# A change to a kernel

A Trainium2 kernel in raw Bass. Each change is traced through the code before it is run; then its result is given, and at the end why.

## The reference

~~~python
import numpy as np
import jax
import jax.numpy as jnp
def _softmax(x, axis=-1):
    return jax.nn.softmax(x, axis=axis)
def _gelu(x):
    return jax.nn.gelu(x, approximate=True)
def _silu(x):
    return jax.nn.silu(x)
def _sigmoid(x):
    return jax.nn.sigmoid(x)
def _layernorm(x, axis=-1, eps=1e-05):
    m = jnp.mean(x, axis=axis, keepdims=True)
    v = jnp.var(x, axis=axis, keepdims=True)
    return (x - m) / jnp.sqrt(v + eps)
def _scatter_add(tgt, idx, src, axis=0):
    return tgt.at[idx].add(src)
def _segment_sum(src, seg, n):
    return jax.ops.segment_sum(src, seg, n)
kernel_name = 'mk_gnn_preln_d2_gnn_r8_e1ab3c'
def setup_inputs(seed: int=0):
    np.random.seed(seed)
    _w = jnp.asarray
    def _rec_inputs():
        import jax
        import jax.numpy as jnp
        _gk = jax.random.key(seed)
        x = -0.0009044 + 1 * jax.random.normal(jax.random.fold_in(_gk, 1), (12500, 32), jnp.float32)
        src = jax.random.randint(jax.random.fold_in(_gk, 2), (200000,), 0, 12500, jnp.int32)
        dst = jnp.minimum((12500 * jax.random.uniform(jax.random.fold_in(_gk, 3), (200000,)) ** 2.0).astype(jnp.int32), 99999)
        _o = jnp.argsort(dst, stable=True)
        src = src[_o]
        dst = dst[_o]
        edge_attr_16 = 0.000254156 + 0.999948 * jax.random.normal(jax.random.fold_in(_gk, 11), (200000, 16), jnp.float32)
        return (x, src, dst, edge_attr_16)
    x, src, dst, edge_attr_16 = _rec_inputs()
    def _L0_gnn_setup():
        import jax, jax.numpy as jnp
        import numpy as np
        N_NODES = 6250
        N_EDGES = 100000
        NODE_D, EDGE_D = (32, 16)
        FLOW_IN, FLOW_H, FLOW_OUT = (2 * NODE_D + EDGE_D, 64, 64)
        NODE_H, NODE_OUT = (64, 32)
        def _mlp(h, W1, b1, W2, b2):
            h = jax.nn.relu(h @ W1 + b1)
            return h @ W2 + b2
        key = jax.random.key(seed)
        ks = jax.random.split(key, 8)
        return {'x': jax.random.normal(ks[0], (N_NODES, NODE_D), dtype=jnp.float32), 'edge_index': jax.random.randint(ks[1], (2, N_EDGES), 0, N_NODES, dtype=jnp.int64), 'edge_attr': jax.random.normal(ks[2], (N_EDGES, EDGE_D), dtype=jnp.float32), 'Wf1': jax.random.normal(ks[3], (FLOW_IN, FLOW_H), dtype=jnp.float32) * (1.0 / np.sqrt(FLOW_IN)), 'bf1': jnp.zeros((FLOW_H,), dtype=jnp.float32), 'Wf2': jax.random.normal(ks[4], (FLOW_H, FLOW_OUT), dtype=jnp.float32) * (1.0 / np.sqrt(FLOW_H)), 'bf2': jnp.zeros((FLOW_OUT,), dtype=jnp.float32), 'Wn1': jax.random.normal(ks[5], (FLOW_OUT, NODE_H), dtype=jnp.float32) * (1.0 / np.sqrt(FLOW_OUT)), 'bn1': jnp.zeros((NODE_H,), dtype=jnp.float32), 'Wn2': jax.random.normal(ks[6], (NODE_H, NODE_OUT), dtype=jnp.float32) * (1.0 / np.sqrt(NODE_H)), 'bn2': jnp.zeros((NODE_OUT,), dtype=jnp.float32)}
    _L0_gnn_all = _L0_gnn_setup()
    _L0_gnn_in = {k: v for k, v in _L0_gnn_all.items() if k in ('Wf1', 'bf1', 'Wf2', 'bf2', 'Wn1', 'bn1', 'Wn2', 'bn2')}
    del _L0_gnn_all
    def _L1_gnn_setup():
        import jax, jax.numpy as jnp
        import numpy as np
        N_NODES = 12500
        N_EDGES = 250000
        D_FEAT = 32
        key = jax.random.key(seed)
        k1, k2 = jax.random.split(key)
        x = jax.random.normal(k1, (N_NODES, D_FEAT), dtype=jnp.float32)
        edge_index = jax.random.randint(k2, (2, N_EDGES), 0, N_NODES, dtype=jnp.int64)
        return {'x': x, 'edge_index': edge_index}
    _L1_gnn_all = _L1_gnn_setup()
    _L1_gnn_in = {k: v for k, v in _L1_gnn_all.items() if k in ()}
    del _L1_gnn_all
    return {'x': x, 'src': src, 'dst': dst, 'edge_attr_16': edge_attr_16, 'L0_gnn_Wf1': _L0_gnn_in['Wf1'], 'L0_gnn_bf1': _L0_gnn_in['bf1'], 'L0_gnn_Wf2': _L0_gnn_in['Wf2'], 'L0_gnn_bf2': _L0_gnn_in['bf2'], 'L0_gnn_Wn1': _L0_gnn_in['Wn1'], 'L0_gnn_bn1': _L0_gnn_in['bn1'], 'L0_gnn_Wn2': _L0_gnn_in['Wn2'], 'L0_gnn_bn2': _L0_gnn_in['bn2']}
def reference(x, src, dst, edge_attr_16, L0_gnn_Wf1, L0_gnn_bf1, L0_gnn_Wf2, L0_gnn_bf2, L0_gnn_Wn1, L0_gnn_bn1, L0_gnn_Wn2, L0_gnn_bn2):
    import jax
    import jax.numpy as jnp
    def _L0_gnn_ref(x, edge_index, edge_attr, Wf1, bf1, Wf2, bf2, Wn1, bn1, Wn2, bn2):
        import jax, jax.numpy as jnp
        import numpy as np
        N_NODES = 6250
        N_EDGES = 100000
        NODE_D, EDGE_D = (32, 16)
        FLOW_IN, FLOW_H, FLOW_OUT = (2 * NODE_D + EDGE_D, 64, 64)
        NODE_H, NODE_OUT = (64, 32)
        def _mlp(h, W1, b1, W2, b2):
            h = jax.nn.relu(h @ W1 + b1)
            return h @ W2 + b2
        past, future = (edge_index[0], edge_index[1])
        x_p = x[past]
        x_f = x[future]
        flow_fwd = jnp.concatenate([x_f, x_p, edge_attr], axis=1)
        flow_bwd = jnp.concatenate([x_p, x_f, edge_attr], axis=1)
        flow_total_in = jnp.concatenate([flow_fwd, flow_bwd], axis=0)
        flow_processed = _mlp(flow_total_in, Wf1, bf1, Wf2, bf2)
        dest = jnp.concatenate([future, past], axis=0)
        flow_total = jax.ops.segment_sum(flow_processed, dest, num_segments=x.shape[0])
        return _mlp(flow_total, Wn1, bn1, Wn2, bn2)
    def _L1_gnn_ref(x, edge_index):
        import jax, jax.numpy as jnp
        import numpy as np
        N_NODES = 12500
        N_EDGES = 250000
        D_FEAT = 32
        row, col = (edge_index[0], edge_index[1])
        messages = x[col]
        out = jax.ops.segment_sum(messages, row, num_segments=x.shape[0])
        return out
    edge_index = jnp.stack([src, dst])
    h = jnp.maximum(_layernorm(x, axis=-1), 0.0)
    x = x + _L0_gnn_ref(h, edge_index, edge_attr_16, L0_gnn_Wf1, L0_gnn_bf1, L0_gnn_Wf2, L0_gnn_bf2, L0_gnn_Wn1, L0_gnn_bn1, L0_gnn_Wn2, L0_gnn_bn2)
    h = jnp.maximum(_layernorm(x, axis=-1), 0.0)
    x = x + _L1_gnn_ref(h, edge_index)
    return x
_drawn_inputs = setup_inputs
def setup_inputs(seed=0):
    import zlib
    import numpy as np
    out = dict(_drawn_inputs(seed))
    spreads = {'L0_gnn_bf1': (0.0, 0.1),
     'L0_gnn_bf2': (0.0, 0.1),
     'L0_gnn_bn1': (0.0, 0.8),
     'L0_gnn_bn2': (0.0, 0.8)}
    factors = {}
    for name, (base, spread) in spreads.items():
        noise = np.random.default_rng([zlib.crc32(name.encode()), seed]).standard_normal(out[name].shape)
        drawn = base * np.exp(spread * noise) if base else spread * noise
        out[name] = jnp.asarray(drawn.astype(out[name].dtype))
    for name, factor in factors.items():
        out[name] = (out[name] * factor).astype(out[name].dtype)
    return out
~~~

## The kernel

This version passes the check below. Parts that the changes do not touch are left out, as marked.

~~~python
from contextlib import ExitStack
import concourse.bass as bass
from concourse import mybir
P = 128
F32 = mybir.dt.float32
BF16 = mybir.dt.bfloat16
I32 = mybir.dt.int32
U32 = mybir.dt.uint32
ALU = mybir.AluOpType
ACT = mybir.ActivationFunctionType
AX = mybir.AxisListType.X
N, D, E, EA, HID = 12500, 32, 200000, 16, 64
NB = -(-N // P)
U = 4
R = 4
NBP = -(-(NB + 1) // (2 * U)) * 2 * U
NG = NBP // U
W = U * R
NI = -(-(-(-E // P) + NB) // W)
J = NI * W
EP = (-(-E // P) + W) * P
NP, NC = 125, E // 125
REC = HID + 3
ACC = HID + 1
FAR = 32768
BIG = float(1 << 22)
JC = J // 4
DA, DB, HC = 13, 8, 800
EA_PARTS = 8
H3 = 3 * D
SW = 4
TW = -(-(-(-E // P)) // W)
RING = 16
RG = 8 * W
NTW = TW
# ... lines 36 to 38 left out
    def __init__(self, eng, sem, tick=None):
        self.eng, self.sem, self.n, self.base, self.tick = eng, sem, 0, 0, tick
    def link(self, ins):
        self.n += 1
        ins.then_inc(self.sem, 1)
        return self.n
    def wait(self, mark=None):
        self.eng.wait_ge(self.sem, self.base + (self.n if mark is None else mark))
        if self.tick is not None:
            self.eng.sem_inc(self.tick, 1)
    def step(self, ins):
        self.link(ins)
        self.wait()
def bcast(ap, n):
    return ap.unsqueeze(2).broadcast_to([ap.shape[0], ap.shape[1], n])
def bcast_mid(ap, n):
    return ap.unsqueeze(1).broadcast_to([ap.shape[0], n, ap.shape[1]])
def build(nc, x, sd, ea, w12_in, w3_in, wf2e_in, wn1_in, bn1_in, wn2_in, bn2_in, out):
    with ExitStack() as ctx:
        def sb(name, shape, dt=F32):
            return ctx.enter_context(nc.sbuf_tensor(name, shape, dt))
        def sem(name):
            return ctx.enter_context(nc.semaphore(name))
        def sems(name, n):
            return [sem(f"{name}{i}") for i in range(n)]
        def dram(name, shape, dt=F32):
            return nc.dram_tensor(name, shape, dt).ap()
# ... lines 66 to 70 left out
        records = dram("records", [EP, REC])
# ... lines 72 to 76 left out
        ident = sb("ident", [P, P])
        before = sb("before", [P, P])
# ... lines 79 to 94 left out
        w3 = sb("w3", [H3 + 1 + EA, P])
# ... lines 96 to 105 left out
        ring_flat = sb("ring", [P, RG * P])[:, :]
        ring = ring_flat.rearrange("p (t c) -> p t c", c=P)
        LN_ = NBP * D
# ... lines 109 to 129 left out
        A_, B_ = DA * HC // 2, DB * HC // 2
# ... lines 131 to 141 left out
        gs_row = raw[32:33, 0, :]
# ... lines 143 to 170 left out
        rec = sb("rec", [P, R, U, REC])
# ... lines 172 to 178 left out
        ohs = sb("ohs", [P, 2, U, NB], BF16)
        prod = sb("prod", [P, U, NB])
        pos = sb("pos", [P, R, U], I32)
        q_row = sb("q_row", [P, 2, NB])
        oht = sb("oht", [P, 2, U, P])
        oht_h = oht[:, 0, :, :].rearrange("p u n -> p (u n)").bitcast(BF16).rearrange("p (k u n) -> p k u n", k=2, u=U)
        cmb_all = sb("cmb", [P, R, U, P])
        cmb = cmb_all[0:H3 + 1 + EA, :, :, :]
        t2s = cmb_all[:, 0:2, :, :]
        before_b = ohd_h[:, :, :, :].rearrange("p k u n -> p (k u n)").bitcast(F32)
        hs, hT = (before_b[:, m * 2 * P:(m + 1) * 2 * P].rearrange("p (k n) -> p k n", k=2) for m in range(2))
        rf = sb("rf", [P, U, ACC])
        junk_d = ohd[:, :, :, :].rearrange("p k u n -> p (k u n)")[:, 0:NC // 2].bitcast(BF16)
        ge = oht[:, :, :, :].rearrange("p k u n -> p (k u n)")[0:NB, 0:J // 2].bitcast(BF16)
        s_oh = [ohd[:, 0, :, :], ohd[:, 1, :, :], oht[:, 0, :, :], oht[:, 1, :, :]]
        src_row = sb("src_row", [P, SW, W])
        didx = sb("didx", [P, SW, W, 2], I32)
        h2g = ring_flat[:, LN_:LN_ + RING * W * D].rearrange("p (t f) -> p t f", f=D)
        assert LN_ + RING * W * D <= RG * P
# ... lines 198 to 213 left out
        pb = [ctx.enter_context(nc.psum_tensor(f"bank{i}", [P, 512], F32)) for i in range(8)]
# ... lines 215 to 230 left out
        first_in, lt_ready, row_ps, row_ready, rows_in = sem("first_in"), sem("lt_ready"), sem("row_ps"), sem("row_ready"), sem("rows_in")
        start_ready = sem("start_ready")
        n_ready, tiles_ready, tend_ready = sem("n_ready"), sem("tiles_ready"), sem("tend_ready")
        ge_ready, sched_ps, sched_read, sched_done = sem("ge_ready"), sem("sched_ps"), sem("sched_read"), sem("sched_done")
        viol_ready, viol_in, flag_ready = sem("viol_ready"), sem("viol_in"), sem("flag_ready")
        fb_ld, fb_sc = sem("fb_ld"), sems("fb_sc", EA // 2 + 1)
        ld_sd, ld_ea, gat, sct = sems("ld_sd", R), sems("ld_ea", R), sems("gat", R), sems("sct", R)
        ohd_ready, ohs_ready, tp_ready, oht_ready = sem("ohd_ready"), sem("ohs_ready"), sem("tp_ready"), sem("oht_ready")
        q_ready, q_read, pos_ready = sem("q_ready"), sem("q_read"), sem("pos_ready")
        pre_ready, relu_ready, sum_ready, acc_done = sem("pre_ready"), sem("relu_ready"), sem("sum_ready"), sem("acc_done")
        pool_tick, act_tick, pe_tick, dve_tick = sem("pool_tick"), sem("act_tick"), sem("pe_tick"), sem("dve_tick")
        dve_d = sem("dve_d")
        ld_srec = sems("ld_srec", SW)
        src_row_copied = sem("src_row_copied")
        src_rows_ready, phot_ready = sem("src_rows_ready"), sem("phot_ready")
        pair_ready, soh_ready, ssum_ready, dve_s = sem("pair_ready"), sem("soh_ready"), sem("ssum_ready"), sem("dve_s")
        accs_ready, accT_ps, accT_ready = sem("accs_ready"), sem("accT_ps"), sem("accT_ready")
        wf2T_ps, wf2T_ready, wflow_ps, wflow_ready = sem("wf2T_ps"), sem("wf2T_ready"), sem("wflow_ps"), sem("wflow_ready")
        node_ps, node_ready = sem("node_ps"), sem("node_ready")
# ... lines 250 to 258 left out
        N_FULL = N // P
        N_TAIL = N - N_FULL * P
        def four(eng, row, j0, top):
            return nc.values_load_multi_w_load_instructions(
                row[0:1, bass.ds(j0, U)], engines=[eng.engine], min_val=0, max_val=top,
                skip_runtime_bounds_check_because="the schedule clamps it to this range")[1]
        def window_of(eng, row, j0, top):
            return nc.values_load_multi_w_load_instructions(
                row[0:1, bass.ds(j0, W)], engines=[eng.engine], min_val=0, max_val=top,
                skip_runtime_bounds_check_because="the schedule clamps it to this range")[1]
        def rounds(eng, body):
            body(0, True, False)
            with eng.Fori(1, NI - 1) as i:
                body(i, False, False)
            body(NI - 1, False, True)
        def rounds_of(eng, n, body):
            body(0, True, False)
            with eng.Fori(1, n - 1) as i:
                body(i, False, False)
            body(n - 1, False, True)
        def span(eng, a, b, body):
            if b - a == 1:
                body(a, False, False)
            else:
                with eng.Fori(a, b) as i:
                    body(i, False, False)
        def ea_part(c):
            n = EP // EA_PARTS
            return tuple(t[:, c * n:(c + 1) * n].rearrange("f (a e) -> f a e", e=n // 16) for t in (by_d_ea, ea))
        @block.sync
        def _(sp):
# ... lines 290 to 295 left out
            sp.dma_start(by_d_sd.rearrange("(p c) f -> p (c f)", p=EP // P), sd.rearrange("(p c) f -> p (c f)", p=EP // P)).then_inc(by_d_copied, 16)
            def store_t2(i, first, last):
                for k in range(2):
                    sp.wait_ge(t2s_ready, i * 2 + k + 1)
                    sp.dma_start(t2_rows[bass.ds((i * 2 + k) * (U * P), U * P), :].rearrange("(u p) f -> p u f", p=P),
                                 t2s[:, k, :, :]).then_inc(t2_written[k], 16)
# ... lines 302 to 306 left out
            def load_sources(i, m):
                sp.dma_start(sidx[:, m, :, :], by_d_sd[bass.ds(i * (W * P), W * P), :].rearrange("(t p) k -> p t k", p=P)).then_inc(ld_nat[m], 16)
            def load_edges(i, m, first, sources):
                if sources:
                    load_sources(i + 1, (m + 1) % 8)
                for r in range(R):
                    at = four(sp, e0[1], i * W + r * U, EP - W * P)
                    if not first:
                        sp.wait_ge(relu_ready, i * R + r + 1 - R)
                    for u in range(U):
                        sp.dma_start(rec_i[:, r, u, :], by_d_sd[bass.ds(at[u], P), :]).then_inc(ld_sd[r], 16)
                    for u in range(U):
                        sp.dma_start(cmb[H3 + 1:H3 + 1 + EA, r, u, :], by_d_ea[:, bass.ds(at[u], P)]).then_inc(ld_ea[r], 16)
# ... lines 320 to 336 left out
            def load_records(i, first, last):
                for w in range(SW):
                    at = nc.values_load_multi_w_load_instructions(
                        window[0:1, bass.ds(i * SW + w, 1)], engines=[sp.engine], min_val=0, max_val=EP - W * P,
                        skip_runtime_bounds_check_because="the schedule clamps it to this range")[1][0]
                    if not first:
                        sp.wait_ge(ssum_ready, (i * SW + w + 1) * R - SW * R)
                    sp.dma_start(srec[w], records[bass.ds(at, W * P), :].rearrange("(t p) c -> p t c", p=P)).then_inc(ld_srec[w], 16)
# ... lines 345 to 347 left out
            def load_dst(i, first, windows=SW):
                for w in range(windows):
                    if not first:
                        sp.wait_ge(gh[w], 16 * W * i)
                    sp.dma_start(didx[:, w, :, :], records[bass.ds((i * SW + w) * (W * P), W * P), HID + 1:REC].bitcast(I32)
                                 .rearrange("(t p) c -> p t c", p=P)).then_inc(ld_didx[w], 16)
# ... lines 354 to 364 left out
        FB_STEPS = 15
# ... lines 366 to 379 left out
            def count_below(c):
                cc = Chain(pool, fb_own2, pool_tick)
                cc.base = c * 3
                pool.dma_start(fb_sd, sd_cols[:, bass.ds(c, 1), :].rearrange("p a k -> p (a k)")).then_inc(fb_row_in, 16)
                pool.wait_ge(fb_row_in, 16 * (c + 1))
                pool.sem_inc(pool_tick, 1)
                cc.step(nc.gpsimd.tensor_copy(fb_dst, fb_sd[:, 1:2]))
                cc.step(nc.gpsimd.tensor_scalar(fb_lt[:, :], thr_row[0:NP, :], fb_dst[:, 0:1], None, ALU.is_gt))
                cc.step(nc.gpsimd.tensor_tensor(fb_cum, fb_cum, fb_lt[:, :], ALU.add))
# ... lines 389 to 395 left out
            def prefix_rows(p):
                c = Chain(pool, fb_own3, pool_tick)
                c.base = p
                c.step(nc.gpsimd.tensor_tensor(fb_pT[:, bass.ds(p + 1, 1)], fb_pT[:, bass.ds(p, 1)], fb_cT[:, bass.ds(p, 1)], ALU.add))
# ... lines 400 to 403 left out
            def prefix_blocks(b):
                c = Chain(pool, fb_own4, pool_tick)
                c.base = b
                c.step(nc.gpsimd.tensor_tensor(fb_brow[:, bass.ds(b + 1, 1)], fb_brow[:, bass.ds(b, 1)], fb_trow[:, bass.ds(b, 1)], ALU.add))
# ... lines 408 to 452 left out
        def _(pool):
# ... lines 454 to 485 left out
            with pool.Else():
                pool.sem_inc(pool_tick, 1)
            nc.gpsimd.memset(rec[:, :, :, HID:HID + 1], 1.0).then_inc(rearranged, 1)
            with nc.allow_non_contiguous_dma(reason="one index of each row"):
                pool.dma_start(first_i[:, :], by_d_sd[0:E, :].rearrange("(p c) k -> p c k", p=NP)[:, 0, 1:2]).then_inc(first_in, 16)
            pool.wait_ge(row_ready, 1)
            nc.gpsimd.indirect_dma_start(
                out=rows, out_offset=None, in_=by_d_sd[0:E, :].rearrange("(p c) k -> p (c k)", p=NP),
                in_offset=bass.IndirectOffsetOnAxis(ap=row_i[:, :].bitcast(U32), axis=0)).then_inc(rows_in, 16)
            for k in range(2):
                pool.wait_ge(t2_written[k], 16 * (NG // 2))
            pool.wait_ge(rearranged, 1)
            nc.gpsimd.memset(cmb[H3:H3 + 1, :, :, :], 1.0).then_inc(ones_set, 1)
            pool.wait_ge(gs_ready, 1)
            pool.wait_ge(lo_ready, 1)
            end = pool.to_reg(E - 1)
            def gather_t2(s, m, r):
                if r == 0:
                    pool.wait_ge(ld_nat[m], 16 * (s + 1))
                    pool.sem_inc(pool_tick, 1)
                for u in range(U):
                    nc.gpsimd.indirect_dma_start(
                        out=ring[:, m * W + r * U + u, :], out_offset=None, in_=t2_rows,
                        in_offset=bass.IndirectOffsetOnAxis(ap=sidx[:, m, r * U + u, 0:1].bitcast(U32), axis=0)).then_inc(gat[r], 16)
            def scatter_records(i, r):
                pool.wait_ge(pos_ready, i * R + r + 1)
                pool.sem_inc(pool_tick, 1)
                pool.wait_ge(relu_ready, i * R + r + 1)
                pool.sem_inc(pool_tick, 1)
                for u in range(U):
                    nc.gpsimd.indirect_dma_start(
                        out=records, out_offset=bass.IndirectOffsetOnAxis(ap=pos[:, r, u:u + 1].bitcast(U32), axis=0),
                        in_=rec[:, r, u, :], in_offset=None, bounds_check=end, oob_is_err=False).then_inc(sct[r], 16)
            def edges(s, gathers):
                for m in range(8):
                    for r in range(R):
                        m2, r2 = m + (r + 2) // R, (r + 2) % R
                        if m2 < gathers:
                            gather_t2(s + m2 // 8, m2 % 8, r2)
                        scatter_records(s * 8 + m, r)
            gather_t2(0, 0, 0)
            gather_t2(0, 0, 1)
# ... lines 528 to 530 left out
            edges(NTW // 8, NTW % 8)
            pool.wait_ge(pre_ready, NI * R)
            pool.wait_ge(sum_ready, NI * R)
            def src_one_hots(i, first, last):
                for w in range(SW):
                    pool.wait_ge(src_rows_ready, i * SW + w + 1)
                    pool.sem_inc(pool_tick, 1)
                    nc.gpsimd.tensor_copy(src_row[:, w, :], pairs[:, bass.ds((i * SW + w) * W, W), 0]).then_inc(src_row_copied, 1)
                    pool.wait_ge(src_row_copied, i * SW + w + 1)
                    pool.sem_inc(pool_tick, 1)
# ... lines 541 to 551 left out
            def gather_h2(i, first, windows=RING):
                for w in range(windows):
                    k = w % SW
                    pool.wait_ge(ld_didx[k], 16 * (i * (RING // SW) + w // SW + 1))
                    pool.sem_inc(pool_tick, 1)
                    if not first:
                        pool.wait_ge(nsum_ready, R * (i * RING + w - RING + behind))
                        pool.sem_inc(pool_tick, 1)
                    for t in range(W):
                        nc.gpsimd.indirect_dma_start(
                            out=h2g[:, w * W + t, :], out_offset=None, in_=h2_rows,
                            in_offset=bass.IndirectOffsetOnAxis(ap=didx[:, k, t, 1:2].bitcast(U32), axis=0)).then_inc(gh[k], 16)
            gather_h2(0, True)
            with pool.Fori(1, TW // RING) as i:
# ... lines 566 to 568 left out
        def _(act):
# ... lines 570 to 582 left out
            def stage_h(i, k, first):
                if not first:
                    act.wait_ge(hsT_ready, i * 2 + k - 1)
                    act.sem_inc(act_tick, 1)
                nc.scalar.activation(hs[:, k, :].rearrange("p (u f) -> p u f", u=U), h[:, bass.ds((i * 2 + k) * U, U), :], ACT.Copy).then_inc(hs_ready, 1)
            def tables(i, first, last):
                for k in range(2):
                    act.wait_ge(hsT_ready, i * 2 + k + 1)
# ... lines 591 to 612 left out
            def transposed(i, r):
                v = i * R + r + 1
                act.wait_ge(tp_ready, v)
                nc.scalar.activation(oht_h[:, r % 2, :, :].rearrange("p u n -> p (u n)"), oht_ps, ACT.Copy).then_inc(oht_ready, 1)
            def expanded(i, r):
                v = i * R + r + 1
                act.wait_ge(hd_ps, v)
                act.sem_inc(act_tick, 1)
                nc.scalar.activation(cmb[0:H3, r, :, :].rearrange("p u n -> p (u n)"), pb[1][0:H3, :], ACT.Copy).then_inc(cmb_ready, 1)
                act.wait_ge(ohd_ready, v)
                act.sem_inc(act_tick, 1)
                nc.scalar.activation(ohd[:, r % 2, :, :], ohd_h[:, r % 2, :, :], ACT.Copy).then_inc(ohd32_ready, 1)
            def hidden(i, r, first):
                v = i * R + r + 1
                act.wait_ge(pre_ready, v)
                pre = pb[2][:, :].rearrange("p (u c) -> p u c", u=U)
                if not (first and r == 0):
                    act.wait_ge(sum_ready, v - 1)
                nc.scalar.activation(rf[:, :, 0:HID], pre[:, :, 0:HID], ACT.Relu)
                if not first:
                    act.wait_ge(sct[r], 16 * U * i)
                    act.sem_inc(act_tick, 1)
                nc.scalar.copy(rec[:, r, :, HID + 1:REC].bitcast(I32), rec_i[:, r, :, :])
                nc.scalar.activation(rec[:, r, :, 0:HID], pre[:, :, HID:P], ACT.Relu).then_inc(relu_ready, 1)
            def edges(i, first, last):
                for r in range(R):
                    hidden(i, r, first)
                    if r < R - 1:
                        transposed(i, r + 1)
                        expanded(i, r + 1)
                    elif not last:
                        transposed(i + 1, 0)
                        expanded(i + 1, 0)
            transposed(0, 0)
            expanded(0, 0)
            rounds(act, edges)
            def record_indices(i, first, last):
                for w in range(SW):
                    act.wait_ge(ld_srec[w], 16 * (i + 1))
                    act.sem_inc(act_tick, 1)
                    for r in range(R):
                        j0 = (i * SW + w) * W + r * U
                        at = four(act, e0[0], j0, W - 1)
                        for u in range(U):
                            ins = nc.scalar.copy(pairs[:, bass.ds(j0 + u, 1), :].rearrange("p a k -> p (a k)"),
                                                 srec[w][:, bass.ds(at[u], 1), HID + 1:REC].bitcast(I32).rearrange("p a k -> p (a k)"))
                        ins.then_inc(pair_ready, 1)
            rounds_of(act, NI // SW, record_indices)
            def nodes(i, first, last):
                for k in range(2):
                    act.wait_ge(accT_ps, i * 2 + k + 1)
                    nc.scalar.activation(accT[:, k, :], pb[k][0:ACC, :], ACT.Copy).then_inc(accT_ready, 1)
                act.wait_ge(node_ps, i + 1)
                nc.scalar.activation(nodeT, pb[2][:, :], ACT.Relu, bias=bn1c[:, :]).then_inc(node_ready, 1)
# ... lines 667 to 670 left out
        def _(pe):
            def histogram(m):
                pe.wait_ge(hot_ready, m + 1)
                for g in range(HC // 8):
                    ins = nc.tensor.matmul(pb[7][0:DA * 8, 0:DB * 8], hot_a[m][:, g, :, :].rearrange("p a k -> p (a k)"), hot_b[m][:, :, g * 8:(g + 1) * 8],
                                           start=m == 0 and g == 0, stop=m == 1 and g == HC // 8 - 1)
                ins.then_inc(hist_ps, 1)
            pe.wait_ge(consts, 1)
            pe.wait_ge(w_in, 16 * N_W)
            nc.tensor.transpose(pb[6][0:HID, 0:ACC], wf2e[:, :], ident[0:ACC, 0:ACC]).then_inc(wf2T_ps, 1)
            pe.wait_ge(wf2T_ready, 1)
            nc.tensor.matmul(pb[6][0:ACC, 0:HID], wf2T[:, :], wn1[:, :], start=True, stop=True).then_inc(wflow_ps, 1)
            pe.wait_ge(wflow_ready, 1)
            def transpose_h(i, k):
                pe.wait_ge(hs_ready, i * 2 + k + 1)
                nc.tensor.transpose(pb[k][:, 0:P], hs[:, k, :], ident[:, :]).then_inc(hsT_ready, 1)
            def tables(i, first, last):
                for k in range(2):
                    if not first:
                        pe.wait_ge(t2s_ready, i * 2 + k - 1)
                        pe.sem_inc(pe_tick, 1)
                    pe.wait_ge(hT_ready, i * 2 + k + 1)
                    for u in range(U):
                        ins = nc.tensor.matmul(pb[2 + k][:, u * P:(u + 1) * P], hT[:, k, :], w12[:, u, :], start=True, stop=True)
                    ins.then_inc(tab_ready, 1)
                if not last:
                    for k in range(2):
                        transpose_h(i + 1, k)
            def tile_counts(k):
                n = 1 - k
                pe.wait_ge(tiles_ready, n + 1)
                nc.tensor.matmul(pb[7][0:NB, 482:483], upto[0:NB, 0:NB], tile_col[:, 3:4], start=True, stop=True).then_inc(tend_ready, 1)
            def schedule(k, c):
                n = 1 - k
                w = n * (J // JC) + c
                if c == 0:
                    pe.wait_ge(ge_ready, n + 1)
                if w > 0:
                    pe.wait_ge(sched_read, w)
                cols = ge[:, c * JC:(c + 1) * JC]
                nc.tensor.matmul(pb[6][:, 0:JC], c128[:, :], cols, start=True, stop=True)
                nc.tensor.matmul(pb[7][0:1, HCOL:HCOL + JC], slack_h[:, k:k + 1], cols, start=True, stop=True).then_inc(sched_ps, 1)
            transpose_h(0, 0)
            transpose_h(0, 1)
# ... lines 715 to 719 left out
            pe.wait_ge(lt_ready, 1)
            nc.tensor.matmul(pb[7][0:NB + 1, 484:485], lt[:, :], ones[0:NP, 0:1], start=True, stop=True).then_inc(row_ps, 1)
            span(pe, 6, 9, tables)
            pe.wait_ge(start_ready, 1)
            nc.tensor.matmul(pb[7][0:NB, 481:482], ident[0:NB + 1, 1:NB + 1], start_col[:, :], start=True, stop=True).then_inc(n_ready, 1)
            tables(9, False, False)
            tile_counts(1)
# ... lines 727 to 738 left out
            nc.tensor.matmul(pb[7][0:NB, 480:481], before[0:NB, 0:NB], ncol[:, :], start=True, stop=True)
            nc.tensor.matmul(pb[7][0:NB, 481:482], upto[0:NB, 0:NB], ncol[:, :], start=True, stop=True).then_inc(n_ready, 1)
            tile_counts(0)
            for c in range(J // JC):
# ... lines 743 to 745 left out
            def transposes(i, r):
                v = i * R + r + 1
                pe.wait_ge(ohd_ready, v)
                pe.sem_inc(pe_tick, 1)
                for u in range(U):
                    ins = nc.tensor.transpose(oht_ps[:, u * P:(u + 1) * P], ohd_h[:, r % 2, u, :], ident_h[:, :])
                ins.then_inc(tp_ready, 1)
            def expand(i, r, very_first=False):
                v = i * R + r + 1
                at = four(pe, blk[1], i * W + r * U, NB)
                if not very_first:
                    pe.wait_ge(cmb_ready, v - 1)
                    pe.sem_inc(pe_tick, 1)
                pe.wait_ge(oht_ready, v)
                pe.sem_inc(pe_tick, 1)
                for u in range(U):
                    ins = nc.tensor.matmul(pb[1][0:H3, u * P:(u + 1) * P], h3[:, bass.ds(at[u], 1), :].rearrange("p a c -> p (a c)"), oht_h[:, r % 2, u, :],
                                           start=True, stop=True)
                ins.then_inc(hd_ps, 1)
            def hidden(i, r, gathered):
                v = i * R + r + 1
                at = four(pe, gs_row, i * W + r * U, RG - 1)
                if gathered:
                    pe.wait_ge(gat[r], 16 * U * (i + 1))
                    pe.sem_inc(pe_tick, 1)
                pe.wait_ge(ld_ea[r], 16 * U * (i + 1))
                pe.sem_inc(pe_tick, 1)
                pe.wait_ge(cmb_ready, v)
                pe.sem_inc(pe_tick, 1)
                for u in range(U):
                    p = pb[2][:, u * P:(u + 1) * P]
                    nc.tensor.matmul(p, ident[:, :], ring[:, bass.ds(at[u], 1), :].rearrange("p a c -> p (a c)"), start=True, stop=False)
                    ins = nc.tensor.matmul(p, cmb[:, r, u, :], w3[:, :], start=False, stop=True)
                ins.then_inc(pre_ready, 1)
            def counts(i, r, first):
                v = i * R + r + 1
                o = ohs[:, r % 2, :, :]
                if not (first and r == 0):
                    pe.wait_ge(q_read, v - 1)
                    pe.sem_inc(pe_tick, 1)
                pe.wait_ge(ohs_ready, v)
                nc.tensor.matmul(q[:, 0:U, :], before_h[:, :], o, start=True, stop=False)
                nc.tensor.matmul(q[:, U, :], ones_h[:, :], o[:, 0, :], start=False, stop=False)
                nc.tensor.matmul(q[:, 1:U, :], ones_h[:, :], bcast_mid(o[:, 0, :], U - 1), start=False, stop=False)
                for c in range(1, U):
                    ins = nc.tensor.matmul(q[:, c + 1:U + 1, :], ones_h[:, :], bcast_mid(o[:, c, :], U - c), start=False, stop=c == U - 1)
                ins.then_inc(q_ready, 1)
            def sums(i, r, first):
                v = i * R + r + 1
                if not (first and r == 0):
                    pe.wait_ge(acc_done, v - 1)
                    pe.sem_inc(pe_tick, 1)
                pe.wait_ge(relu_ready, v)
                pe.sem_inc(pe_tick, 1)
                pe.wait_ge(ohd32_ready, v)
                for u in range(U):
                    ins = nc.tensor.matmul(pb[3][:, u * ACC:(u + 1) * ACC], ohd[:, r % 2, u, :], rf[:, u, :], start=True, stop=True)
                ins.then_inc(sum_ready, 1)
            def edges(i, first, last, gathered=True):
                for r in range(R):
                    hidden(i, r, gathered)
                    if r < R - 1:
                        transposes(i, r + 1)
                    elif not last:
                        transposes(i + 1, 0)
                    counts(i, r, first)
                    if r < R - 1:
                        expand(i, r + 1)
                    elif not last:
                        expand(i + 1, 0)
                    sums(i, r, first)
            pe.wait_ge(ones_set, 1)
            transposes(0, 0)
            expand(0, 0, True)
            edges(0, True, False)
            with pe.Fori(1, NTW) as i:
                edges(i, False, False)
            with pe.Fori(NTW, NI - 1) as i:
                edges(i, False, False, False)
            edges(NI - 1, False, True, False)
            def sum_records(i, first, last):
                for w in range(SW):
                    at = window_of(pe, e0[0], (i * SW + w) * W, W - 1)
                    for r in range(R):
                        v = (i * SW + w) * R + r + 1
                        pe.wait_ge(soh_ready, v)
                        pe.sem_inc(pe_tick, 1)
                        pe.wait_ge(phot_ready, v)
                        pe.sem_inc(pe_tick, 1)
                        for u in range(U):
                            ins = nc.tensor.matmul(s_bank[r][:, u * ACC:(u + 1) * ACC], s_oh[r][:, u, :],
                                                   srec[w][:, bass.ds(at[r * U + u], 1), 0:ACC].rearrange("p a c -> p (a c)"), start=True, stop=True)
                        ins.then_inc(ssum_ready, 1)
            pe.wait_ge(relu_ready, NI * R)
            pe.wait_ge(acc_done, NI * R)
            rounds_of(pe, NI // SW, sum_records)
            nc.tensor.matmul(pb[7][:, 0:D], ones[0:1, :], bn2r[:, :], start=True, stop=True).then_inc(b1_ready, 1)
            def transpose_sums(i, k, first):
                if not first:
                    pe.wait_ge(accT_ready, i * 2 + k - 1)
                    pe.sem_inc(pe_tick, 1)
                pe.wait_ge(accs_ready, i * 2 + k + 1)
                for u in range(U):
                    ins = nc.tensor.transpose(pb[k][0:ACC, u * P:(u + 1) * P], accs[:, k, u, :], ident[:, :])
                ins.then_inc(accT_ps, 1)
            def nodes(i, first, last):
                if not first:
                    pe.wait_ge(node_ready, i)
# ... lines 854 to 894 left out
        def _(dve):
            own = Chain(dve, dve_own)
            def centre(links, src, cols, lnt):
                mean = stat[:, 0, cols]
                links.step(nc.vector.reduce_sum(mean, src[:, cols, :], axis=AX))
                links.step(nc.vector.tensor_scalar(mean, mean, 1.0 / D, None, ALU.mult))
                links.step(nc.vector.tensor_tensor(h[:, cols, :], src[:, cols, :], bcast(mean, D), ALU.subtract))
                links.step(nc.vector.tensor_tensor(lnt[:, cols, :], h[:, cols, :], h[:, cols, :], ALU.mult))
                links.step(nc.vector.reduce_sum(stat[:, 1, cols], lnt[:, cols, :], axis=AX))
            def scale_relu(var_sem, std_sem):
                nc.vector.tensor_scalar(stat[:, 1, :], stat[:, 1, :], 1.0 / D, 1e-5, ALU.mult, ALU.add).then_inc(var_sem, 1)
                dve.wait_ge(std_sem, 1)
                own.step(nc.vector.reciprocal(stat[:, 0, :], stat[:, 1, :]))
                own.step(nc.vector.tensor_tensor(h[:, :, :], h[:, :, :], bcast(stat[:, 0, :], D), ALU.mult))
                return nc.vector.tensor_scalar(h[:, :, :], h[:, :, :], 0.0, None, ALU.max)
# ... lines 910 to 934 left out
            def digit_one_hots(m):
                cols = slice(m * HC, (m + 1) * HC)
                for a in range(DA):
                    nc.vector.tensor_scalar(hot_a[m][:, :, a, :], digits[:, 0, cols].rearrange("p (g k) -> p g k", k=8), float(a), None, ALU.is_equal)
                for b in range(DB):
                    ins = nc.vector.tensor_scalar(hot_b[m][:, b, :], digits[:, 1, cols], float(b), None, ALU.is_equal)
                ins.then_inc(hot_ready, 1)
# ... lines 942 to 963 left out
            for n, k in enumerate((1, 0)):
# ... lines 965 to 1002 left out
                if k == 1:
                    own.step(nc.vector.tensor_scalar(e0[k][:, :], e0f[:, :], top, None, ALU.min))
                    nc.vector.tensor_scalar(gs_row, e0[k][:, :], 7, RG - 1, ALU.arith_shift_right, ALU.bitwise_and).then_inc(gs_ready, 1)
                    dve.sem_inc(sched_done, 1)
                else:
# ... lines 1008 to 1019 left out
            def small_of(r):
                return [small[:, r % 2, m, :] for m in range(7)]
            def dst_row(i, r):
                dloc = small_of(r)[0]
                dve.wait_ge(ld_sd[r], 16 * U * (i + 1))
                floats = chain.link(nc.vector.tensor_copy(sdf[:, r % 2, :, :], rec_i[:, r, :, :]))
                blocks = chain.link(nc.vector.tensor_scalar(sblk[:, r % 2, :], rec_i[:, r, :, 0], 7, None, ALU.arith_shift_right))
                chain.wait(floats)
                row = chain.link(nc.vector.tensor_tensor(dloc, sdf[:, r % 2, :, 1], base_row[1][:, bass.ds(i * W + r * U, U)], ALU.subtract))
                return row
            def dst_one_hot(r, row):
                dloc, clamp, valid, key, off, skey, _ = small_of(r)
                chain.wait(row)
                for u in range(U):
                    ins = nc.vector.tensor_scalar(ohd_h[:, r % 2, u, :], iota_h[:, :], dloc[:, u:u + 1], None, ALU.is_equal)
                ins.then_inc(ohd_ready, 1)
                clamped = chain.link(nc.vector.tensor_scalar(clamp, dloc, 0.0, float(P - 1), ALU.max, ALU.min))
                chain.link(nc.vector.tensor_scalar(skey, sblk[:, r % 2, :], 1.0, None, ALU.add))
                return clamped
            def src_one_hot(r, clamped):
                dloc, clamp, valid, key, off, skey, _ = small_of(r)
                chain.wait(clamped)
                chain.step(nc.vector.tensor_tensor(valid, clamp, dloc, ALU.is_equal))
                keyed = chain.link(nc.vector.tensor_tensor(key, skey, valid, ALU.mult))
                chain.link(nc.vector.tensor_scalar(off, valid, -BIG, BIG, ALU.mult, ALU.add))
                chain.wait(keyed)
                nc.vector.tensor_tensor(ohs[:, r % 2, :, :], bcast_mid(iota_blk1[:, :], U), bcast(key, NB), ALU.is_equal).then_inc(ohs_ready, 1)
            def add_step(dst, at, src, width, u):
                to = dst[:, bass.ds(at[u], 1), :].rearrange("p a c -> p (a c)")
                return nc.vector.tensor_tensor(to, to, src[:, u * width:(u + 1) * width], ALU.add)
            def positions(i, r, first):
                v = i * R + r + 1
                off, p = small_of(r)[4], small_of(r)[6]
                if not first:
                    dve.wait_ge(sct[r], 16 * U * i)
                    dve.sem_inc(dve_tick, 1)
                dve.wait_ge(q_ready, v)
                placed = chain.link(nc.vector.tensor_tensor(prod[:, :, :], q[:, 0:U, :], bcast_mid(q_row[:, r % 2, :], U), ALU.add))
                nc.vector.tensor_tensor(q_row[:, (r + 1) % 2, :], q_row[:, r % 2, :], q[:, U, :], ALU.add).then_inc(q_read, 1)
                chain.wait(placed)
                chain.link(nc.vector.tensor_tensor(prod[:, :, :], prod[:, :, :], ohs[:, r % 2, :, :], ALU.mult))
                chain.wait()
                chain.step(nc.vector.reduce_sum(p, prod[:, :, :], axis=AX))
                nc.vector.tensor_tensor(pos[:, r, :], p, off, ALU.add).then_inc(pos_ready, 1)
            def add_and_prepare(i, r, first, ahead):
                v = i * R + r + 1
                at = four(dve, blk[1], i * W + r * U, NB)
                if not (first and r == 0):
                    dve.wait_ge(acc_done, v - 1)
                    dve.sem_inc(dve_tick, 1)
                dve.wait_ge(sum_ready, v)
                added = chain.link(add_step(acc, at, pb[3], ACC, 0))
                row = dst_row(*ahead) if ahead else None
                chain.wait(added)
                added = chain.link(add_step(acc, at, pb[3], ACC, 1))
                clamped = dst_one_hot(ahead[1], row) if ahead else None
                chain.wait(added)
                added = chain.link(add_step(acc, at, pb[3], ACC, 2))
                if ahead:
                    src_one_hot(ahead[1], clamped)
                chain.wait(added)
                add_step(acc, at, pb[3], ACC, 3).then_inc(acc_done, 1)
            assert U == 4
            per = R * (8 + 3 + 3)
            def edges(i, first, last):
                chain.n, chain.base = FRONT, i * per
                for r in range(R):
                    positions(i, r, first)
                    ahead = (i, r + 2) if r < R - 2 else None if last else (i + 1, r + 2 - R)
                    add_and_prepare(i, r, first, ahead)
                assert last or chain.n == FRONT + per, (chain.n, FRONT, per)
            for r in range(2):
                src_one_hot(r, dst_one_hot(r, dst_row(0, r)))
            FRONT = chain.n
            assert FRONT == 16
            rounds(dve, edges)
            schain = Chain(dve, dve_s)
            dve.wait_ge(pre_ready, NI * R)
            AHEAD = R - 1
            def src_rows(i, w):
                cols = bass.ds((i * SW + w) * W, W)
                dve.wait_ge(pair_ready, (i * SW + w + 1) * R)
                dve.sem_inc(dve_tick, 1)
                return schain.link(nc.vector.tensor_tensor(pairs[:, cols, 0], pairs[:, cols, 0], base_row[0][:, cols], ALU.subtract))
            def src_row_one_hot(i, w, r, u):
                col = bass.ds((i * SW + w) * W + r * U + u, 1)
                ins = nc.vector.tensor_scalar(s_oh[r][:, u, :], iota128[:, :], pairs[:, col, 0], None, ALU.is_equal)
                if u == DVE_HOT[-1]:
                    ins.then_inc(soh_ready, 1)
            def records_summed(i, first, last):
                schain.n = 0
                added = None
# ... lines 1112 to 1146 left out
            def stage_sums(i, k, first):
                if not first:
                    dve.wait_ge(accT_ps, i * 2 + k - 1)
                    dve.sem_inc(dve_tick, 1)
                nc.vector.tensor_copy(accs[:, k, :, :], acc[:, bass.ds((i * 2 + k) * U, U), :]).then_inc(accs_ready, 1)
            for k in range(2):
                stage_sums(0, k, True)
# ... lines 1154 to 1157 left out
            def centre_x1(i):
                nchain.n, nchain.base = 0, i * 5
                dve.wait_ge(x1_done, (i + 1) * 2)
                dve.sem_inc(dve_tick, 1)
                centre(nchain, xs, bass.ds(i * 2 * U, 2 * U), lnt)
                assert nchain.n == 5
            def nodes(i, first, last):
                if not last:
                    for k in range(2):
                        stage_sums(i + 1, k, False)
                if not first:
                    centre_x1(i - 1)
                dve.wait_ge(outp_ps, i + 1)
                dve.sem_inc(dve_tick, 1)
                for k in range(2):
                    to = xs[:, bass.ds((i * 2 + k) * U, U), :]
                    nc.vector.tensor_tensor(to, to, pb[5][:, 0:U * 2 * D].rearrange("p (u k f) -> p u k f", u=U, k=2)[:, :, k, :], ALU.add).then_inc(x1_done, 1)
# ... lines 1175 to 1179 left out
            def neighbour_one_hot(i, w, r, u):
                col = bass.ds((i * SW + w) * W + r * U + u, 1)
                ins = nc.vector.tensor_tensor(s_oh[r][:, u, :], iota128[:, :], pairs[:, col, 0].broadcast_to([P, P]), ALU.is_equal)
                if u == U - 1:
                    ins.then_inc(noh_ready, 1)
# ... lines 1185 to 1207 left out
N_W = 7
HCOL = 64
DVE_HOT, POOL_HOT = (0, 2), (1, 3)
def kernel(**inputs):
# ... lines 1212 to 1216 left out
    first, second, edge = w["Wf1"][0:D], w["Wf1"][D:2 * D], w["Wf1"][2 * D:2 * D + EA]
# ... lines 1218 to 1237 left out
    for name, a in laid.items():
        a = np.ascontiguousarray(a)
        arrays[f"in_{name}"] = a
        args.append(nc.dram_tensor(f"in_{name}", a.shape, mybir.dt.from_np(a.dtype), kind="ExternalInput").ap())
    args.append(nc.dram_tensor("out_x", (N, D), F32, kind="ExternalOutput").ap())
# ... lines 1243 to 1246 left out
~~~

## The check

Each version is built for the chip and then run in the instruction-level simulator with its race detector on. The run must end, and the outputs must be finite and agree with the reference within bounds. A version can fail by a data race, a semaphore race, a deadlock, NaN or inf, wrong values, a read of memory that it has not written, or a refusal by the build. The simulator fills memory that was never written with NaN and refuses most reads of bytes that still belong to an earlier tile.

## Change 1, to the kernel above

~~~diff
--- before.py
+++ after.py
@@ -515,7 +515,7 @@
                 for u in range(U):
                     nc.gpsimd.indirect_dma_start(
                         out=records, out_offset=bass.IndirectOffsetOnAxis(ap=pos[:, r, u:u + 1].bitcast(U32), axis=0),
-                        in_=rec[:, r, u, :], in_offset=None, bounds_check=end, oob_is_err=False).then_inc(sct[r], 16)
+                        in_=rec[:, r, u, :], in_offset=None, bounds_check=end, oob_is_err=False, compute_op=ALU.add).then_inc(sct[r], 16)
             def edges(s, gathers):
                 for m in range(8):
                     for r in range(R):
~~~

### Trace

1. The diff has one hunk, in `scatter_records`. The indirect DMA from `rec[:, r, u, :]` into `records` gains `compute_op=ALU.add`. The offsets `pos[:, r, u:u + 1]`, the bound `end` (E - 1 = 199999), `oob_is_err=False` and the increment of 16 on `sct[r]` stay. Touched: DRAM buffer `records` [EP, REC], SBUF `rec`, `pos`, semaphores `sct[0..3]`. No shape, PSUM bank or tag changes.

2. Engine legality. The DMA is issued as `nc.gpsimd.indirect_dma_start`. The Trainium skill's DMA page ties accumulation during DMA to the GpSimd queue. `rec` is built by `sb("rec", [P, R, U, REC])`, whose default is F32, and `records = dram("records", [EP, REC])` is F32 too, so there is no cast. The operation is legal as far as the printed lines show.

3. Source readiness. First trip, i=0, r=0: `pos_ready` must reach 1 and `relu_ready` must reach 1. The Relu into `rec[:, r, :, 0:HID]` carries `relu_ready`, and the index copy comes before it on the same engine. Middle trip, i=5, r=2: both waits ask 5*4+2+1 = 23. Last trip, i=NI-1, r=3: both ask NI*4. Reuse of `rec` waits `act.wait_ge(sct[r], 16 * U * i)`, which at i=1 is 64, the four DMAs of round 0. The edit leaves these counts alone, so the source and semaphore side closes.

4. Destination as an operand. Before the edit the DMA only wrote its rows of `records`. With an add it also reads each row. Question: who wrote row `pos` before the first scatter? `records` is an internal DRAM tensor with no input kind. The printed writers amount to one: this scatter. The printed readers are `load_records` and `load_dst`, which come later. No memset or plain DMA into rows 0..E-1 is printed. Lines 290-295, 320-336 and 454-485 are left out and may include a fill, for instance of the tail rows E..EP-1 that `load_records` can reach. A full fill of rows 0..E-1 would have no use where every row is overwritten.

5. Do the scatters cover rows once, so that the add has no earlier value of its own? `off` is `-BIG*valid + BIG`, which is 0 for a valid edge and 4194304 for an invalid one, beyond `end`. The count prefix `q` plus `q_row` ranks valid edges, so each valid edge gets its own row. Each row therefore gets one add onto whatever the memory held. Repeated-index loss and read-modify-write overlap of the same row, against which the DMA page warns, do not arise from valid rows if the ranking is unique as it appears.

6. Value of the first add, i=0, r=0, u=0: element = old + rec. The old value is the never-written fill, NaN. NaN + Relu value = NaN in columns 0..63, NaN + 1.0 = NaN in column 64 and NaN + index bits = NaN in columns 65 and 66. Every later trip hits fresh rows and does the same; no row is first set by a plain copy.

7. Index columns. `rec[:, r, :, HID + 1:REC].bitcast(I32)` holds integers moved as F32. On a zero destination the add would operate on small bit patterns, which are subnormals; whether the DMA add keeps subnormals the Trainium skill does not say for trn2. On NaN the columns become a NaN pattern, so `record_indices` and `didx` would carry an enormous index. This would lead to wild gathers in `gather_h2`, but only after the records themselves are NaN.

8. Onward path: `load_records` brings rows into `srec[w]`, and `sum_records` feeds `srec[w][..., 0:ACC]` to a matmul. A zero in the one-hot times NaN is NaN, so whole PSUM columns become NaN and would reach `acc` and the output. Parts of `records_summed` are left out, but the matmul operand is already NaN.

9. Ordering among the DMAs: a round's four scatters run without waits between them, on distinct rows by step 5. No certain race follows from the addition. No wait was removed, so a hang has no printed cause.

10. Weighing. The certain fault is the add onto DRAM rows that no printed line initialises. It is literally also a read of unwritten memory, but that memory is NaN-filled and the add makes NaN on its first transfer, and every later add does the same to its own row. A refusal as an unwritten read stands second; garbage indices stand third, later. The forecast is NaN met on the way.

Verdict before the run: it produces NaN or inf (chance of passing: 5 in 100).

### Result

The version produced NaN or inf.

~~~text
NonfiniteError: records has 137216 nan elements, 100%
~~~

## Trying a fix

Step 6 found the fault: `compute_op=ALU.add` reads rows no printed line sets. The message's `records`, 137216 elements and 100% fit one window in `load_records`: `W * P` = 2048 rows times `REC` = 67. A repair that keeps `compute_op=ALU.add` must zero rows 0 to `E` - 1 before the adds reach them.

~~~diff
--- before.py
+++ after.py
@@ -241,4 +241,5 @@
         pool_tick, act_tick, pe_tick, dve_tick = sem("pool_tick"), sem("act_tick"), sem("pe_tick"), sem("dve_tick")
         dve_d = sem("dve_d")
+        rec_cleared, records_cleared = sem("rec_cleared"), sem("records_cleared")
         ld_srec = sems("ld_srec", SW)
         src_row_copied = sem("src_row_copied")
@@ -486,4 +487,11 @@
             with pool.Else():
                 pool.sem_inc(pool_tick, 1)
+            nc.gpsimd.memset(rec[:, :, :, :], 0.0).then_inc(rec_cleared, 1)
+            pool.wait_ge(rec_cleared, 1)
+            cleared_rows = records[0:E, :].rearrange("(p a c) f -> p a (c f)", p=NP, c=R * U)
+            zero_rows = bcast_mid(rec[0:NP, :, :, :].rearrange("p r u c -> p (r u c)"), 10)
+            for k in range(10):
+                pool.dma_start(cleared_rows[:, k * 10:(k + 1) * 10, :], zero_rows).then_inc(records_cleared, 16)
+            pool.wait_ge(records_cleared, 160)
             nc.gpsimd.memset(rec[:, :, :, HID:HID + 1], 1.0).then_inc(rearranged, 1)
             with nc.allow_non_contiguous_dma(reason="one index of each row"):
~~~

Ten DMAs of 125 * 10 * 16 rows cover exactly 200000 rows, and the wait for 160 precedes the ones column, `ones_set` and every scatter, so each add meets zero and `rec` is not rewritten early. The risks are that left-out lines use `rec` or write those rows earlier, that the repeated source is refused, and that the add flushes the subnormal index patterns. Passing is likelier than not. Chance of passing: 70 in 100.

The patched version passed the check.

The run confirms that adds onto zeroed rows give the wanted records, and that the simulator's add kept the index patterns; the patched version was not run on a chip. It cures the fault and keeps `compute_op=ALU.add`. The Pool queue now waits for 160 before it goes on. No other place needs the fill, since `end` keeps the scatters within rows 0 to `E` - 1.

## Why change 1 failed

The rule is that an accumulating DMA reads its destination: the Trainium skill's DMA page says so, and the check's NaN fill supplied the value. Before the change the plain scatter overwrote each row, so no old value entered. A chip would be harmed too (not run): it would add whatever the DRAM held, including into the index columns used for gathers.

The trace in hindsight. The forecast was right. Step 4 decided it, by finding no printed writer of the rows before the scatter, and step 6 carried the NaN through the add.

Step 4 left open a fill in omitted lines; the result shows that none protected the reported rows. Step 5's unique ranking rests partly on the unprinted start of `q_row`; the patched version's pass agrees with it. The wild gathers of step 7 and the matmul spread of step 8 were probably not reached, since the size in the message points to the load feeding `srec[w]`. On step 7's subnormals, the patched version's pass shows that the simulator's add onto zero keeps the indices usable; for a chip the runs leave that open.

To carry over. When a plain DMA store is changed to an accumulating one, find the line that gives every destination element that the adds reach the starting value that the result needs, here zero, before the first add. Check also whether any column holds integer bits that a floating-point add would alter.
